# A change to a kernel

A Trainium2 kernel in Tile for eight cores. Each change is traced through the code before it is run; then its result is given, and at the end why.

## The inputs

From the reference program:

~~~python
kernel_name = 'mk_seq_preln_d1_jaxref_r8_f9361c'
~~~

The reference program's inputs, by name, type and shape, before any split over the cores:

~~~text
L0_attn_hidden_states: bfloat16 [4, 512, 512]
L0_attn_q_weight: bfloat16 [512, 512]
L0_attn_q_scale: bfloat16 [512]
L0_attn_k_weight: bfloat16 [128, 512]
L0_attn_k_scale: bfloat16 [128]
L0_attn_v_weight: bfloat16 [128, 512]
L0_attn_v_scale: bfloat16 [128]
L0_attn_o_weight: bfloat16 [512, 512]
L0_attn_o_scale: bfloat16 [512]
L0_ffn_w1: bfloat16 [1792, 512]
L0_ffn_mean_w1: bfloat16 [1792, 512]
L0_ffn_w2: bfloat16 [512, 1792]
L0_ffn_mean_w2: bfloat16 [512, 1792]
L0_ffn_w3: bfloat16 [1792, 512]
L0_ffn_mean_w3: bfloat16 [1792, 512]
~~~

## The kernel

This version passes the check below.

~~~python
from contextlib import ExitStack
import concourse.bass as bass
from concourse import masks, mybir
AX = ("core_a", "core_b", "hbm")
G8 = [list(range(8))]
F32 = mybir.dt.float32
BF = mybir.dt.bfloat16
F16 = mybir.dt.float16
ALU = mybir.AluOpType
ACT = mybir.ActivationFunctionType
X = mybir.AxisListType.X
HID = 512
INTER = 1792
SHI = INTER // 8
MSC = 256.0
TB = 2.0**50
def input_shard_spec():
    return {
        "L0_attn_hidden_states": (("core_a", "core_b"), None, None),
        "L0_attn_o_weight": (AX, None),
        "L0_attn_o_scale": (AX,),
        "L0_ffn_w1": (AX, None),
        "L0_ffn_mean_w1": (AX, None),
        "L0_ffn_w3": (AX, None),
        "L0_ffn_mean_w3": (AX, None),
        "L0_ffn_w2": (AX, None),
        "L0_ffn_mean_w2": (AX, None),
    }
def kernel(tc, ins, outs):
    nc = tc.nc
    out = outs[0]
    A = {k.replace("L0_attn_", "").replace("L0_ffn_", "f_"): v for k, v in ins.items()}
    ENG = mybir.EngineType
    with ExitStack() as es:
        const = es.enter_context(tc.sbuf_pool(name="const", bufs=1))
        wk2 = es.enter_context(tc.sbuf_pool(name="wk2", bufs=2))
        wkp = es.enter_context(tc.sbuf_pool(name="wkp", bufs=10))
        psx = es.enter_context(tc.psum_pool(name="psx", bufs=2))
        psm = es.enter_context(tc.psum_pool(name="psm", bufs=3))
        pss = es.enter_context(tc.psum_pool(name="pss", bufs=1))
        es.enter_context(tc.manual_schedule(engines={ENG.PE, ENG.Activation, ENG.DVE, ENG.Pool, ENG.SP}))
        x = A["hidden_states"]
        x_all = const.tile([128, 4, HID], BF, name="x_all")
        wn = const.tile([128, 6, HID], BF, name="wn")
        xv = x[0].rearrange("(t p) f -> p t f", p=128)
        qv = A["q_weight"][:, :].rearrange("(t p) f -> p t f", p=128)
        scb = const.tile([128, 8], BF, name="scb")
        nc.sync.dma_start(out=x_all[:, 0:2, :], in_=xv[:, 0:2, :])
        nc.scalar.dma_start(out=wn[:, 4, :], in_=A["k_weight"][:, :])
        nc.sync.dma_start(out=x_all[:, 2:4, :], in_=xv[:, 2:4, :])
        nc.sync.dma_start(out=wn[:, 0:2, :], in_=qv[:, 0:2, :])
        nc.scalar.dma_start(out=scb[:, 4:5], in_=A["k_scale"][:].rearrange("(p o) -> p o", o=1))
        nc.sync.dma_start(out=scb[:, 0:4], in_=A["q_scale"][:].rearrange("(t p) -> p t", p=128))
        nc.sync.dma_start(out=wn[:, 2:4, :], in_=qv[:, 2:4, :])
        fw = const.tile([112, 2, 2, HID], BF, name="fw")
        fm = const.tile([112, 2, 2, HID], BF, name="fm")
        for w, nm in ((0, "1"), (1, "3")):
            nc.sync.dma_start(out=fw[:, w, :, :], in_=A["f_w" + nm][:, :].rearrange("(c p) f -> p c f", p=112))
            nc.sync.dma_start(out=fm[:, w, :, :], in_=A["f_mean_w" + nm][:, :].rearrange("(c p) f -> p c f", p=112))
        fw2 = const.tile([128, 896], BF, name="fw2")
        fm2 = const.tile([128, 896], BF, name="fm2")
        nc.sync.dma_start(out=fw2[:], in_=A["f_w2"][:, :].rearrange("h (two f) -> (h two) f", two=2))
        nc.sync.dma_start(out=fm2[:], in_=A["f_mean_w2"][:, :].rearrange("h (two f) -> (h two) f", two=2))
        nc.sync.dma_start(out=wn[:, 5, :], in_=A["v_weight"][:, :])
        nc.sync.dma_start(out=scb[:, 5:6], in_=A["v_scale"][:].rearrange("(p o) -> p o", o=1))
        wo = const.tile([64, HID], BF, name="wo")
        nc.sync.dma_start(out=wo[:], in_=A["o_weight"][:, :])
        nc.sync.dma_start(out=scb[:64, 6:7], in_=A["o_scale"][:].rearrange("(p o) -> p o", o=1))
        wz = const.tile([128, 512], BF, name="wz")
        nc.vector.memset(wz[:].bitcast(F32), 0.0)
        half = const.tile([128, 1], F32, name="half")
        nc.vector.memset(half[:], -0.5)
        selq = const.tile([128, 2, 4, 4, 32], F16, name="selq")
        nc.vector.memset(selq[:].rearrange("p t r j s -> p (t r j s)").bitcast(F32), 0.0)
        selk = const.tile([128, 8, 32], F16, name="selk")
        nc.vector.memset(selk[:].rearrange("p g s -> p (g s)").bitcast(F32), 0.0)
        mpads = []
        for i in range(4):
            mp = const.tile([128, 4, 128], BF, name=f"mpad{i}")
            nc.vector.memset(mp[:].rearrange("p r s -> p (r s)").bitcast(F32), 0.0)
            mpads.append(mp)
        pid = nc.vector.partition_id()
        dume = const.tile([128, 1], F32, name="dume")
        nc.scalar.activation(out=dume[:], in_=half[:], func=ACT.Exp)
        id16 = const.tile([128, 128], F16, name="id16")
        masks.make_identity(nc, id16[:])
        WqT = const.tile([128, 2, 4, 4, 4, 32], F16, name="WqT")
        WkT = const.tile([128, 4, 8, 32], F16, name="WkT")
        nc.gpsimd.memset(WkT[:].rearrange("p k g s -> p (k g) s")[:, :, 16:32].bitcast(F32), 0.0)
        nc.gpsimd.memset(WqT[:].rearrange("p a k r j s -> p (a k r j) s")[:, :, 16:32].bitcast(F32), 0.0)
        idb = const.tile([128, 128], BF, name="idb")
        nc.vector.tensor_copy(out=idb[:], in_=id16[:])
        kb = const.tile([128, 1], F32, name="kb")
        idr = id16[:].rearrange("p (j s) -> p j s", s=32)
        nc.vector.tensor_reduce(out=kb[:], in_=idr[:, :, 16:17], axis=mybir.AxisListType.XY, op=ALU.add)
        nc.vector.tensor_scalar(out=kb[:], in0=kb[:], scalar1=MSC, scalar2=None, op0=ALU.mult)
        nc.vector.tensor_copy(out=selk[:, :, 0:16], in_=id16[:].rearrange("p (g s) -> p g s", s=16))
        for tp in range(2):
            for jl in range(2):
                nc.vector.tensor_copy(out=selq[:, tp, :, 2 * tp + jl, 0:16],
                                      in_=id16[:, jl * 64:(jl + 1) * 64].rearrange("p (r s) -> p r s", s=16))
        for i in range(6):
            wps = psx.tile([128, 512], F32, name="wps", tag="ex")
            nc.tensor.matmul(wps[:], lhsT=wz[:, 0:128], rhs=wz[:], start=True, stop=True)
        xnT = const.tile([128, 4, 512], F16, name="xnT")
        asum = const.tile([128, 8], F32, name="asum")
        cs = const.tile([128, 8], F32, name="cs")
        ch = const.tile([128, 8], F16, name="ch")
        WvT = const.tile([128, 4, 128], F16, name="WvT")
        def stats(xt, nm):
            st = wk2.tile([128, 6], F32, name="st" + nm)
            nc.vector.bn_stats(out=st[:], in_=xt)
            return st
        def rstd2(sts, nm):
            n = len(sts)
            mv = wk2.tile([128, n, 2], F32, name="mv" + nm)
            for i, st in enumerate(sts):
                nc.vector.bn_aggr(out=mv[:, i, :], in_=st[:])
            ve = wk2.tile([128, n], F32, name="ve" + nm)
            nc.vector.tensor_scalar(out=ve[:], in0=mv[:, :, 1], scalar1=1e-5, scalar2=None, op0=ALU.add)
            rs = wk2.tile([128, n], F32, name="rs" + nm)
            nc.gpsimd.tensor_tensor(out=rs[:], in0=ve[:], in1=half[:].to_broadcast([128, n]), op=ALU.pow)
            return mv, rs
        def wabs(t):
            src, n = (wn[:, t, :], 128) if t < 6 else (wo[:], 64)
            junk = wk2.tile([128, HID], BF, name="junk")
            nc.scalar.activation(out=junk[:n], in_=src, func=ACT.Abs, accum_out=asum[:n, t:t + 1])
        def wscale(lo, hi, n=128):
            nc.vector.scalar_tensor_tensor(out=cs[:n, lo:hi], in0=asum[:n, lo:hi], scalar=HID * 1e-8,
                                           in1=scb[:n, lo:hi], op0=ALU.max, op1=ALU.mult)
        idp = idb[:].rearrange("p (j r s) -> p r j s", j=2, r=4)
        def wtrans(t):
            if t == 4:
                tp = psx.tile([128, 4, 128], BF, name="wtp", tag="ex")
                for k in range(4):
                    nc.tensor.transpose(tp[:, k, :], wn[:, t, k * 128:(k + 1) * 128], idb[:])
                nc.scalar.activation(out=WkT[:].rearrange("p k g s -> p (k g) s")[:, :, 0:16],
                                     in_=tp[:].rearrange("p k (e s) -> p (k e) s", s=16), func=ACT.Sign)
            else:
                tp = psx.tile([128, 4, 4, 2, 16], F32, name="wtq", tag="ex")
                for k in range(4):
                    nc.tensor.matmul(tp[:, k], lhsT=wn[:, t, k * 128:(k + 1) * 128], rhs=idp, start=True, stop=True)
                j0 = 2 * (t % 2)
                nc.scalar.activation(out=WqT[:, t // 2].rearrange("p k r j s -> p (k r) j s")[:, :, j0:j0 + 2, 0:16],
                                     in_=tp[:].rearrange("p k r j s -> p (k r) j s"), func=ACT.Sign)
        sgs, Ds = {}, {}
        def wsg(t, dt):
            n = 128 if t < 6 else 64
            src = wn[:, t, :] if t < 6 else wo[:]
            wabs(t)
            sg = const.tile([128, HID], dt, name=f"sg{t}")
            nc.scalar.activation(out=sg[:n], in_=src, func=ACT.Sign)
            sgs[t] = sg
        def wD(t, dt):
            n = 128 if t < 6 else 64
            wscale(t, t + 1, n)
            D = const.tile([128, 128], dt, name=f"D{t}")
            idt = idb if dt == BF else id16
            nc.vector.tensor_scalar(out=D[:n, :n], in0=idt[:n, :n], scalar1=cs[:n, t:t + 1], scalar2=1.0 / HID,
                                    op0=ALU.mult, op1=ALU.mult)
            Ds[t] = D
        def wT(t, dst):
            n = 128 if t < 6 else 64
            tp = psm.tile([128, 4, n], F32, name=f"dtp{t}", tag="mx")
            for k in range(4):
                nc.tensor.matmul(tp[:, k, :], lhsT=sgs[t][:n, k * 128:(k + 1) * 128], rhs=Ds[t][:n, :n], start=True,
                                 stop=True)
            nc.scalar.copy(out=dst[:], in_=tp[:])
        cqk = const.tile([128, 2, 4], F32, name="cqk")
        ckp = const.tile([128, 2], F32, name="ckp")
        def kscale():
            wscale(4, 5)
            nc.vector.tensor_scalar(out=ch[:, 4:5], in0=cs[:, 4:5], scalar1=1.0 / HID, scalar2=None, op0=ALU.mult)
            ps = psm.tile([128, 2], F32, name="ckps", tag="mx")
            for a in range(2):
                nc.tensor.matmul(ps[:, a:a + 1], lhsT=selk[:, 4 * a:4 * a + 4, :].rearrange("p g s -> p (g s)"),
                                 rhs=ch[:, 4:5], start=True, stop=True)
            nc.vector.tensor_copy(out=ckp[:], in_=ps[:])
        def qsc_a(a):
            wscale(2 * a, 2 * a + 2)
            nc.vector.tensor_scalar(out=ch[:, 2 * a:2 * a + 2], in0=cs[:, 2 * a:2 * a + 2], scalar1=1.0 / HID, scalar2=None,
                                    op0=ALU.mult)
        def qsc_b(a):
            ps = psm.tile([128, 4], F32, name="cqps", tag="mx")
            for r in range(4):
                for tp in range(2):
                    nc.tensor.matmul(ps[:, r:r + 1], lhsT=selq[:, tp, r].rearrange("p j s -> p (j s)"),
                                     rhs=ch[:, 2 * a + tp:2 * a + tp + 1], start=tp == 0, stop=tp == 1)
            nc.vector.tensor_scalar(out=cqk[:, a, :], in0=ps[:], scalar1=0.25, scalar2=ckp[:, a:a + 1],
                                    op0=ALU.mult, op1=ALU.mult)
        def xnorm(t, mv, rs, i):
            xn = wk2.tile([128, HID], F16, name="xn")
            nc.vector.tensor_scalar(out=xn[:], in0=x_all[:, t, :], scalar1=mv[:, i, 0:1], scalar2=rs[:, i:i + 1],
                                    op0=ALU.subtract, op1=ALU.mult)
            return xn
        def xtrans(t, xn):
            tp = psm.tile([128, 4, 128], F16, name="tp", tag="mx")
            for k in range(4):
                nc.tensor.transpose(tp[:, k, :], xn[:, k * 128:(k + 1) * 128], id16[:])
            return tp
        def xevac(t, tp, act):
            dst = xnT[:, :, t * 128:(t + 1) * 128]
            if act:
                nc.scalar.copy(out=dst, in_=tp[:])
            else:
                nc.vector.tensor_copy(out=dst, in_=tp[:])
        KT = const.tile([128, 2, 512], F16, name="KT")
        KTm = const.tile([128, 2, 4, 512], F16, name="KTm")
        for a in range(2):
            nc.gpsimd.memset(KTm[:, a].rearrange("p j k -> p (j k)").bitcast(F32), 0.0)
        JO = (2, 3, 0, 1)
        def kproj(a, h, pool, tag):
            ps = pool.tile([128, 256], F32, name="kps", tag=tag)
            c = slice(h * 256, (h + 1) * 256)
            for k in range(4):
                nc.tensor.matmul(ps[:], lhsT=WkT[:, k, 4 * a:4 * a + 4, :].rearrange("p j s -> p (j s)"),
                                 rhs=xnT[:, k, c], start=k == 0, stop=k == 3)
            return ps
        def kevac0(h, ps):
            c = slice(h * 256, (h + 1) * 256)
            for j in JO:
                g = slice(32 * j, 32 * j + 32)
                if h == 0:
                    nc.scalar.activation(out=KTm[g, 0, j, c], in_=ps[g, :], func=ACT.Identity, bias=kb[g])
                else:
                    nc.vector.tensor_scalar(out=KTm[g, 0, j, c], in0=ps[g, :], scalar1=kb[g], scalar2=None, op0=ALU.add)
        kt1 = const.tile([128, 512], F16, name="kt1")
        def kevac1(h, ps):
            nc.scalar.activation(out=kt1[:, h * 256:(h + 1) * 256], in_=ps[:], func=ACT.Identity, bias=kb[:])
        def kmask1():
            for j in JO:
                g = slice(32 * j, 32 * j + 32)
                nc.gpsimd.tensor_copy(out=KTm[g, 1, j, :], in_=kt1[g, :])
        QT = const.tile([128, 2, 4, 256], F16, name="QT")
        xo = const.tile([128, 4, 256], F16, name="xo")
        def qproj(a, r, pool, tag):
            ps = pool.tile([128, 256], F32, name="qps", tag=tag)
            for k in range(4):
                nc.tensor.matmul(ps[:], lhsT=WqT[:, a, k, r].rearrange("p j s -> p (j s)"), rhs=xo[:, k, :],
                                 start=k == 0, stop=k == 3)
            nc.scalar.activation(out=QT[:, a, r, :], in_=ps[:], func=ACT.Copy, scale=cqk[:, a, r:r + 1])
        V = const.tile([128, 4, 8, 17], BF, name="V")
        vps = {}
        def vproj(pool, tag, ts):
            if ts[0] == 0:
                vpt = pool.tile([128, 4, 128], F32, name="vps", tag=tag)
                vps[0] = vpt
            ps = vps[0]
            for t in ts:
                for k in range(4):
                    nc.tensor.matmul(ps[:, t, :], lhsT=xnT[:, k, t * 128:(t + 1) * 128], rhs=WvT[:, k, :],
                                     start=k == 0, stop=k == 3)
            if ts[-1] == 3:
                nc.scalar.copy(out=V[:, :, :, 0:16], in_=ps[:].rearrange("p t (g d) -> p t g d", d=16))
        def warm(n):
            for i in range(n):
                wps = psm.tile([128, 512], F32, name="wps2", tag="mx")
                nc.tensor.matmul(wps[:], lhsT=wz[:, 0:128], rhs=wz[:], start=True, stop=True)
        wabs(4)
        wtrans(4)
        warm(2)
        s0 = stats(x_all[:, 0, :], "a")
        s1 = stats(x_all[:, 1, :], "b")
        mv0, rs0 = rstd2([s0, s1], "a")
        s2 = stats(x_all[:, 2, :], "a")
        s3 = stats(x_all[:, 3, :], "b")
        mv1, rs1 = rstd2([s2, s3], "a")
        wtrans(0)
        warm(2)
        wabs(0)
        wabs(1)
        xn0 = xnorm(0, mv0, rs0, 0)
        xn1 = xnorm(1, mv0, rs0, 1)
        tp0 = xtrans(0, xn0)
        tp1 = xtrans(1, xn1)
        xevac(0, tp0, True)
        xevac(1, tp1, True)
        wtrans(1)
        kscale()
        xn2 = xnorm(2, mv1, rs1, 0)
        xn3 = xnorm(3, mv1, rs1, 1)
        tp2 = xtrans(2, xn2)
        tp3 = xtrans(3, xn3)
        xevac(2, tp2, False)
        xevac(3, tp3, True)
        k0 = kproj(0, 0, psx, "ex")
        k1 = kproj(0, 1, psm, "mx")
        wtrans(2)
        nc.vector.tensor_copy(out=xo[:], in_=xnT[:, :, bass.ds((pid % 2) * 256, 256)])
        qsc_a(0)
        kevac0(1, k1)
        kevac0(0, k0)
        qsc_b(0)
        qproj(0, 0, psm, "mx")
        qproj(0, 1, psm, "mx")
        wabs(2)
        W13 = const.tile([128, 8, INTER], BF, name="W13")
        W2 = const.tile([128, 8, 14, 64], BF, name="W2")
        Wo = const.tile([128, 8, 4, 64], BF, name="Wo")
        sW13 = const.tile([128, 8, SHI], BF, name="sW13")
        sW2 = const.tile([128, 14, 64], BF, name="sW2")
        sWo = const.tile([128, 4, 64], BF, name="sWo")
        every = const.tile([128, 8, 4], F32, name="every")
        d = const.tile([112, 2, 2, HID], BF, name="d")
        d2 = const.tile([128, 896], BF, name="d2")
        co = const.tile([128, 4], F32, name="co")
        sd = const.tile([112, 2, 2, HID], BF, name="sd")
        sd2 = const.tile([128, 896], BF, name="sd2")
        nco = const.tile([128, 4], F32, name="nco")
        flat = lambda ap: ap.rearrange("p c f -> p (c f)")
        ones = const.tile([128, 128], F32, name="ones")
        nc.gpsimd.memset(ones[:], 1.0)
        part = const.tile([128, 4], F32, name="part")
        nc.gpsimd.memset(part[:], 0.0)
        nc.gpsimd.memset(V[:, :, :, 16:17], 1.0)
        def fp_d(w):
            a, b, o, t = (fw[:, w], fm[:, w], d[:, w], sd[:, w]) if w < 2 else (fw2[:], fm2[:], d2[:], sd2[:])
            nc.gpsimd.tensor_tensor(out=o, in0=a, in1=b, op=ALU.subtract)
            nc.gpsimd.tensor_scalar(out=t, in0=o, scalar1=TB, scalar2=TB, op0=ALU.mult, op1=ALU.mult)
        for w in range(3):
            fp_d(w)
        pidg = nc.gpsimd.partition_id()
        x_own = const.tile([128, 2, HID], BF, name="x_own")
        def xown():
            nc.gpsimd.tensor_copy(out=x_own[:], in_=x_all[:, bass.ds((pidg % 2) * 2, 2), :])
        def fp_abs(w):
            jf = wk2.tile([128, 1024], BF, name="junkf")
            if w < 2:
                nc.scalar.activation(out=jf[:112, :], in_=flat(d[:, w]), func=ACT.Abs, accum_out=part[:112, w:w + 1])
            else:
                nc.scalar.activation(out=jf[:, :896], in_=d2[:], func=ACT.Abs, accum_out=part[:, 2:3])
        def fp_x():
            with tc.collective(replica_groups=G8, shared_outs=[every[:]], sems=1) as cc:
                (s0,) = cc.sems
                inc = cc.remote_dma_broadcast_einops(every[:], part[:], remote_sem=s0, repeat="R p f -> S p R f")
                cc.wait_inc(s0, inc, acquire=[every[:]])
        def fp_coef():
            tot = const.tile([128, 4], F32, name="tot")
            nc.vector.tensor_reduce(out=tot[:], in_=every[:].rearrange("p r f -> p f r"), axis=X, op=ALU.add)
            cps = psm.tile([128, 4], F32, name="cps", tag="mx")
            nc.tensor.matmul(cps[:], lhsT=ones[:], rhs=tot[:], start=True, stop=True)
            nc.vector.tensor_scalar(out=co[:], in0=cps[:], scalar1=1.0 / (HID * INTER), scalar2=None, op0=ALU.mult)
            nc.vector.tensor_scalar(out=nco[:], in0=co[:], scalar1=-1.0, scalar2=None, op0=ALU.mult)
        def fp_mix(w):
            n = 112 if w < 2 else 128
            t, b = (flat(sd[:, w]), flat(fm[:, w])) if w < 2 else (sd2[:], fm2[:])
            nc.vector.tensor_scalar(out=t, in0=t, scalar1=co[:n, w:w + 1], scalar2=nco[:n, w:w + 1], op0=ALU.min,
                                    op1=ALU.max)
            nc.gpsimd.tensor_tensor(out=t, in0=t, in1=b, op=ALU.add)
        def fp_w(w, b):
            tp = psm.tile([128, 2, SHI], BF, name="ftp", tag="mx")
            for kl in range(2):
                k = 2 * b + kl
                for c in range(2):
                    nc.tensor.transpose(tp[:, kl, c * 112:(c + 1) * 112], sd[:, w, c, k * 128:(k + 1) * 128],
                                        idb[:112, :112])
            nc.scalar.copy(out=sW13[:, w * 4 + 2 * b:w * 4 + 2 * b + 2, :], in_=tp[:])
        def fp_w2(lo, hi):
            tp = psm.tile([128, hi - lo, 128], BF, name="ftp2", tag="mx")
            for c in range(lo, hi):
                nc.tensor.transpose(tp[:, c - lo, :], sd2[:, c * 128:(c + 1) * 128], idb[:])
            nc.scalar.activation(out=sW2[:].rearrange("p (two c) h -> p two c h", two=2)[:, :, lo:hi, :],
                                 in_=tp[:].rearrange("p c (h two) -> p two c h", two=2), func=ACT.Copy, scale=0.5)
        def fp_gather():
            with tc.collective(replica_groups=G8, shared_outs=[W13[:], W2[:], Wo[:]], sems=3) as cc:
                s0, s1, s2 = cc.sems
                i2 = cc.remote_dma_broadcast_einops(Wo[:].rearrange("p r k h -> p r (k h)"),
                                                    sWo[:].rearrange("p k h -> p (k h)"), remote_sem=s2,
                                                    repeat="R p f -> S p R f")
                i0 = cc.remote_dma_broadcast_einops(W13[:], sW13[:], remote_sem=s0, repeat="R p k i -> S p k (R i)")
                i1 = cc.remote_dma_broadcast_einops(W2[:].rearrange("p r t h -> p r (t h)"),
                                                    sW2[:].rearrange("p t h -> p (t h)"), remote_sem=s1,
                                                    repeat="R p f -> S p R f")
                cc.wait_inc(s2, i2, acquire=[Wo[:]])
                cc.wait_inc(s0, i0, acquire=[W13[:]])
                cc.wait_inc(s1, i1, acquire=[W2[:]])
        Q2 = {}
        units = [(0, 0), (0, 1), (1, 0), (1, 1)]
        MX = 5
        def M(step):
            qt, a = units[step // 8]
            i = step % 4
            r = (step % 8) // 4 * 2 + i // 2
            jp = 1 - i % 2
            mp = mpads[qt * 2 + a]
            if step < MX:
                ps2 = psx.tile([128, 2, 512], F32, name="mps2", tag="ex")
            for jl in range(2):
                j = 2 * jp + jl
                if step < MX:
                    ps = ps2[:, jl, :]
                else:
                    ps1 = psm.tile([128, 512], F32, name="mps", tag="mx")
                    ps = ps1[:]
                if False:
                    g = slice(32 * j, 32 * j + 16)
                    nc.tensor.matmul(ps, lhsT=QT[g, a, r, qt * 128:(qt + 1) * 128], rhs=KTm[g, a, j, :], start=True, stop=True)
                else:
                    nc.tensor.matmul(ps, lhsT=QT[:, a, r, qt * 128:(qt + 1) * 128], rhs=KTm[:, a, j, :], start=True,
                                     stop=True)
                if step >= MX:
                    nc.vector.tensor_reduce(out=mp[:, r, 32 * j + 16:32 * j + 17], in_=ps, axis=X, op=ALU.max,
                                            negate=True)
            if step < MX:
                mo = mp[:, r, :].rearrange("p (j s) -> p j s", s=32)[:, 2 * jp:2 * jp + 2, 16]
                nc.vector.tensor_reduce(out=mo, in_=ps2[:], axis=X, op=ALU.max, negate=True)
        def T(hu):
            qt, a = units[hu // 2]
            rh = hu % 2
            mp = mpads[qt * 2 + a]
            mst = psx.tile([128, 2, 128], BF, name="mst", tag="ex")
            for rl in range(2):
                nc.tensor.transpose(mst[:, rl, :], mp[:, 2 * rh + rl, :], idb[:])
            q2 = wk2.tile([128, 2, 128], F16, name="q2")
            nc.vector.scalar_tensor_tensor(out=q2[:], in0=mst[:], scalar=1.0 / MSC,
                                           in1=QT[:, a, 2 * rh:2 * rh + 2, qt * 128:(qt + 1) * 128], op0=ALU.mult,
                                           op1=ALU.add)
            Q2[hu] = q2
        attn, PT, PVt = {}, {}, {}
        def E(e):
            hu = e // 4
            a = units[hu // 2][1]
            ktp, jp = e % 4 // 2, e % 2
            q2 = Q2[hu]
            ps = psx.tile([128, 2, 2, 256], F32, name="sps", tag="ex")
            for ktl in range(2):
                for jl in range(2):
                    j, kt = 2 * jp + jl, 2 * ktp + ktl
                    if False:
                        g = slice(32 * j, 32 * j + 17)
                        nc.tensor.matmul(ps[:, jl, ktl, :], lhsT=KTm[g, a, j, kt * 128:(kt + 1) * 128], rhs=q2[g],
                                         start=True, stop=True)
                    else:
                        nc.tensor.matmul(ps[:, jl, ktl, :], lhsT=KTm[:, a, j, kt * 128:(kt + 1) * 128], rhs=q2[:],
                                         start=True, stop=True)
            p = wkp.tile([128, 2, 2, 2, 128], BF, name="p")
            nc.scalar.activation(out=p[:], in_=ps[:].rearrange("p j k (r q) -> p j k r q", r=2), func=ACT.Exp)
            PT[hu, jp, ktp] = p
        def PV(hu, j):
            a = units[hu // 2][1]
            jp, jl = j // 2, j % 2
            if j == 0:
                pvn = pss.tile([128, 8, 17], F32, name="pv", tag="pv")
                PVt[hu] = pvn
            pv = PVt[hu]
            for rl in range(2):
                for kt in range(4):
                    nc.tensor.matmul(pv[:, j * 2 + rl, :], lhsT=PT[hu, jp, kt // 2][:, jl, kt % 2, rl, :],
                                     rhs=V[:, kt, 4 * a + j, :], start=kt == 0, stop=kt == 3)
        def norm(hu):
            qt, a = units[hu // 2]
            rh = hu % 2
            if qt not in attn:
                atn = wk2.tile([128, HID], BF, name="attn")
                attn[qt] = atn
            at, pv = attn[qt], PVt[hu]
            rec = wk2.tile([128, 8, 1], F32, name="rec")
            nc.vector.reciprocal(out=rec[:], in_=pv[:, :, 16:17])
            ov = at[:, a * 256:a * 256 + 256].rearrange("p (j r d) -> p j r d", r=4, d=16)[:, :, 2 * rh:2 * rh + 2, :]
            nc.vector.tensor_tensor(out=ov, in0=pv[:, :, 0:16].rearrange("p (j r) d -> p j r d", r=2),
                                    in1=rec[:].rearrange("p (j r) o -> p j r o", r=2).to_broadcast([128, 4, 2, 16]),
                                    op=ALU.mult)
        X1, HT, GG, AT, YP = {}, {}, {}, {}, {}
        def tail_a(qt, ks):
            at = attn[qt]
            if ks[0] == 0:
                atn = wk2.tile([128, 4, 128], BF, name="atT")
                AT[qt] = atn
            tp = psm.tile([128, len(ks), 128], BF, name="ttp", tag="mx")
            for i, k in enumerate(ks):
                nc.tensor.transpose(tp[:, i, :], at[:, k * 128:(k + 1) * 128], idb[:])
            nc.scalar.copy(out=AT[qt][:, ks[0]:ks[-1] + 1, :], in_=tp[:])
        def tail_y(qt, ks):
            if ks[0] == 0:
                ypt = psm.tile([128, 8, 64], F32, name="yp", tag="mx")
                YP[qt] = ypt
                nc.tensor.matmul(ypt[:].rearrange("p r h -> p (r h)"), lhsT=idb[:], rhs=x_own[:, qt, :], start=True,
                                 stop=False)
            for k in ks:
                nc.tensor.matmul(YP[qt][:], lhsT=AT[qt][:, k, :], rhs=Wo[:, :, k, :], start=False, stop=k == 3)
        def tail_b(qt):
            yp = YP[qt][:].rearrange("p r h -> p (r h)")
            mv, rs = rstd2([stats(yp, "c")], "c")
            x1 = wk2.tile([128, HID], F32, name="x1")
            nc.scalar.copy(out=x1[:], in_=yp)
            X1[qt] = x1
            return mv, rs
        def tail_c(qt, mv, rs):
            h = wk2.tile([128, HID], BF, name="h")
            nc.vector.tensor_scalar(out=h[:], in0=X1[qt][:], scalar1=mv[:, 0, 0:1], scalar2=rs[:, 0:1],
                                    op0=ALU.subtract, op1=ALU.mult)
            tp = psm.tile([128, 4, 128], BF, name="ttp", tag="mx")
            for k in range(4):
                nc.tensor.transpose(tp[:, k, :], h[:, k * 128:(k + 1) * 128], idb[:])
            hT = wk2.tile([128, 4, 128], BF, name="hT")
            nc.scalar.copy(out=hT[:], in_=tp[:])
            HT[qt] = hT
            G = wk2.tile([128, 14, 128], BF, name="G")
            GG[qt] = G
        def ffn(qt, m):
            hT, G = HT[qt], GG[qt]
            ps = psm.tile([128, 2, 2, 128], F32, name="gu", tag="mx")
            for w in range(2):
                for ml in range(2):
                    it = 2 * m + ml
                    for k in range(4):
                        nc.tensor.matmul(ps[:, w, ml, :], lhsT=W13[:, w * 4 + k, it * 128:(it + 1) * 128],
                                         rhs=hT[:, k, :], start=k == 0, stop=k == 3)
            th = wk2.tile([128, 2, 128], BF, name="th")
            nc.scalar.activation(out=th[:], in_=ps[:, 0], func=ACT.Tanh, scale=0.5)
            sg = wk2.tile([128, 2, 128], F32, name="sgt")
            nc.vector.scalar_tensor_tensor(out=sg[:], in0=th[:], scalar=1.0, in1=ps[:, 0], op0=ALU.add, op1=ALU.mult)
            nc.vector.tensor_tensor(out=G[:, 2 * m:2 * m + 2, :], in0=sg[:], in1=ps[:, 1], op=ALU.mult)
        FO = {}
        def fin_mm(its):
            if its[0] == 0:
                fon = psm.tile([128, 8, 64], F32, name="fo", tag="mx")
                FO[0] = fon
            for it in its:
                nc.tensor.matmul(FO[0][:], lhsT=GG[0][:, it, :], rhs=W2[:, :, it, :], start=it == 0, stop=it == 13)
        of = out[:, :, :].rearrange("b (hf qt q) f -> qt q (b hf) f", hf=2, qt=2)
        def send(qt, o, c0, n):
            oal = const.tile([128, 8, n], BF, name=f"oall{qt}_{c0}")
            with tc.collective(replica_groups=G8, shared_outs=[oal[:]], sems=1) as cc:
                (s0,) = cc.sems
                inc = cc.remote_dma_broadcast_einops(oal[:], o[:], remote_sem=s0, repeat="R p f -> S p R f")
                cc.wait_inc(s0, inc, acquire=[oal[:]])
            nc.sync.dma_start(out=of[qt, :, :, c0:c0 + n], in_=oal[:])
        def fin_out():
            o = const.tile([128, HID], BF, name="o0")
            nc.vector.tensor_tensor(out=o[:], in0=FO[0][:].rearrange("p r h -> p (r h)"), in1=X1[0][:], op=ALU.add)
            send(0, o, 0, HID)
        def fin_parts(parts):
            c0 = 0
            for n in parts:
                fo = psm.tile([128, n // 64, 64], F32, name="foh", tag="mx")
                for it in range(14):
                    nc.tensor.matmul(fo[:], lhsT=GG[1][:, it, :], rhs=W2[:, c0 // 64:(c0 + n) // 64, it, :], start=it == 0,
                                     stop=it == 13)
                o = const.tile([128, n], BF, name=f"oh{c0}")
                nc.vector.tensor_tensor(out=o[:], in0=fo[:].rearrange("p r h -> p (r h)"),
                                        in1=X1[1][:, c0:c0 + n], op=ALU.add)
                send(1, o, c0, n)
                c0 += n
        rest, mr = {}, {}
        LAG = 6
        F = {}
        def at_step(st, *fs):
            F.setdefault(st, []).extend(fs)
        def stash(dct, key, fn):
            dct[key] = fn()
        def k1p(h):
            kevac1(h, kproj(1, h, psm, "mx"))
        at_step(0, lambda: qproj(0, 2, psm, "mx"), lambda: wtrans(3), lambda: wabs(3))
        at_step(1, lambda: qproj(0, 3, psm, "mx"), lambda: qsc_a(1), lambda: k1p(0), lambda: fp_abs(0))
        at_step(2, lambda: k1p(1), lambda: fp_abs(1), lambda: qsc_b(1), kmask1, xown)
        at_step(3, lambda: qproj(1, 0, psm, "mx"), lambda: fp_abs(2), fp_x)
        at_step(4, lambda: qproj(1, 1, psm, "mx"), lambda: wsg(5, F16))
        at_step(5, lambda: wD(5, F16), lambda: wT(5, WvT))
        at_step(6, lambda: vproj(psm, "mx", (0, 1)))
        at_step(7, lambda: vproj(psm, "mx", (2, 3)))
        at_step(8, lambda: qproj(1, 2, psm, "mx"), fp_coef)
        at_step(9, lambda: qproj(1, 3, psm, "mx"), lambda: fp_mix(0))
        at_step(10, lambda: wsg(6, BF), lambda: fp_mix(1))
        at_step(11, lambda: wD(6, BF), lambda: fp_mix(2))
        at_step(12, lambda: fp_w(0, 0))
        at_step(13, lambda: fp_w(0, 1))
        at_step(14, lambda: fp_w(1, 0))
        at_step(15, lambda: fp_w(1, 1))
        at_step(16, lambda: wT(6, sWo))
        at_step(17, lambda: fp_w2(0, 4))
        at_step(18, lambda: fp_w2(4, 7), fp_gather)
        for hu in range(8):
            o = 4 * hu + LAG
            at_step(o + 4, lambda hu=hu: PV(hu, 0), lambda hu=hu: PV(hu, 1))
            at_step(o + 5, lambda hu=hu: PV(hu, 2), lambda hu=hu: PV(hu, 3))
            at_step(o + 6, lambda hu=hu: norm(hu))
        at_step(25, lambda: tail_a(0, (0, 1, 2, 3)))
        at_step(26, lambda: tail_y(0, (0, 1)))
        at_step(27, lambda: tail_y(0, (2, 3)), lambda: stash(mr, 0, lambda: tail_b(0)))
        at_step(29, lambda: tail_c(0, *mr[0]))
        at_step(32, lambda: ffn(0, 0), lambda: ffn(0, 1))
        at_step(34, lambda: ffn(0, 2))
        at_step(35, lambda: ffn(0, 3))
        at_step(37, lambda: ffn(0, 4))
        at_step(38, lambda: tail_a(1, (0, 1)), lambda: tail_y(1, (0, 1)))
        at_step(39, lambda: ffn(0, 5), lambda: ffn(0, 6))
        at_step(42, lambda: fin_mm(range(0, 2)), lambda: tail_a(1, (2, 3)), lambda: fin_mm(range(2, 4)),
                lambda: tail_y(1, (2, 3)),
                lambda: stash(mr, 1, lambda: tail_b(1)),
                lambda: fin_mm(range(4, 14)), lambda: tail_c(1, *mr[1]), lambda: fin_out())
        for m in range(7):
            at_step(46, lambda m=m: ffn(1, m))
        at_step(47, lambda: fin_parts((256, 256)))
        for st in range(48):
            if st < 32:
                M(st)
            if 0 <= st - LAG < 32:
                E(st - LAG)
            if st % 4 == 0 and 4 <= st <= 32:
                T(st // 4 - 1)
            for f in F.get(st, []):
                f()
~~~

## The check

Each version is built for the chip and then run in the instruction-level simulator with its race detector on. The run must end, and the outputs must be finite and agree with the reference within bounds. A version can fail by a data race, a semaphore race, a deadlock, NaN or inf, wrong values, a read of memory that it has not written, or a refusal by the build. The simulator fills memory that was never written with NaN and refuses most reads of bytes that still belong to an earlier tile. Tile gives a tile its slot at its first write; tiles of one tag take their slots in the order in which the code first writes them, while other ready work may be reordered; a deadlock over slots is found when the kernel is built. The race detector takes semaphore waits and drains, with what follows from them, as order. Queue order serves between TensorE's matmuls and transposes, except in the row-tile case below; on another engine it does not order a compute instruction's write after an earlier compute instruction's read, whatever the distance. It also counts as data races, when nothing orders them, two engines on one PSUM bank and 32-partition quadrant, reads included; two matmuls from different row tiles of one tiling mode into one bank and quadrant; and two Pool instructions in which different Q7 cores both read or both write the same 16 partitions, the cores being counted from each operand's start partition. A wait on an engine's compute instruction covers its earlier compute instructions. Most reads of SBUF or PSUM bytes last written under another tensor's name are refused, padding included.

## Change 1, to the kernel above

~~~diff
--- before.py
+++ after.py
@@ -36,7 +36,8 @@
         wk2 = es.enter_context(tc.sbuf_pool(name="wk2", bufs=2))
         wkp = es.enter_context(tc.sbuf_pool(name="wkp", bufs=10))
         psx = es.enter_context(tc.psum_pool(name="psx", bufs=2))
-        psm = es.enter_context(tc.psum_pool(name="psm", bufs=3))
+        pmm = es.enter_context(tc.psum_pool(name="pmm", bufs=2))
+        psm = es.enter_context(tc.psum_pool(name="psm", bufs=1))
         pss = es.enter_context(tc.psum_pool(name="pss", bufs=1))
         es.enter_context(tc.manual_schedule(engines={ENG.PE, ENG.Activation, ENG.DVE, ENG.Pool, ENG.SP}))
         x = A["hidden_states"]
@@ -194,7 +195,7 @@
                                     op0=ALU.subtract, op1=ALU.mult)
             return xn
         def xtrans(t, xn):
-            tp = psm.tile([128, 4, 128], F16, name="tp", tag="mx")
+            tp = pmm.tile([128, 4, 128], F16, name="tp", tag="mm")
             for k in range(4):
                 nc.tensor.transpose(tp[:, k, :], xn[:, k * 128:(k + 1) * 128], id16[:])
             return tp
@@ -292,7 +293,7 @@
         kevac0(0, k0)
         qsc_b(0)
         qproj(0, 0, psm, "mx")
-        qproj(0, 1, psm, "mx")
+        qproj(0, 1, psx, "ex")
         wabs(2)
         W13 = const.tile([128, 8, INTER], BF, name="W13")
         W2 = const.tile([128, 8, 14, 64], BF, name="W2")
@@ -334,9 +335,10 @@
                 (s0,) = cc.sems
                 inc = cc.remote_dma_broadcast_einops(every[:], part[:], remote_sem=s0, repeat="R p f -> S p R f")
                 cc.wait_inc(s0, inc, acquire=[every[:]])
+        tot = const.tile([128, 4], F32, name="tot")
+        def fp_tot():
+            nc.vector.tensor_reduce(out=tot[:], in_=every[:].rearrange("p r f -> p f r"), axis=X, op=ALU.add)
         def fp_coef():
-            tot = const.tile([128, 4], F32, name="tot")
-            nc.vector.tensor_reduce(out=tot[:], in_=every[:].rearrange("p r f -> p f r"), axis=X, op=ALU.add)
             cps = psm.tile([128, 4], F32, name="cps", tag="mx")
             nc.tensor.matmul(cps[:], lhsT=ones[:], rhs=tot[:], start=True, stop=True)
             nc.vector.tensor_scalar(out=co[:], in0=cps[:], scalar1=1.0 / (HID * INTER), scalar2=None, op0=ALU.mult)
@@ -376,34 +378,23 @@
                 cc.wait_inc(s1, i1, acquire=[W2[:]])
         Q2 = {}
         units = [(0, 0), (0, 1), (1, 0), (1, 1)]
-        MX = 5
         def M(step):
             qt, a = units[step // 8]
             i = step % 4
             r = (step % 8) // 4 * 2 + i // 2
             jp = 1 - i % 2
             mp = mpads[qt * 2 + a]
-            if step < MX:
-                ps2 = psx.tile([128, 2, 512], F32, name="mps2", tag="ex")
             for jl in range(2):
                 j = 2 * jp + jl
-                if step < MX:
-                    ps = ps2[:, jl, :]
-                else:
-                    ps1 = psm.tile([128, 512], F32, name="mps", tag="mx")
-                    ps = ps1[:]
+                ps = pmm.tile([128, 512], F32, name="mps", tag="mm")
                 if False:
                     g = slice(32 * j, 32 * j + 16)
-                    nc.tensor.matmul(ps, lhsT=QT[g, a, r, qt * 128:(qt + 1) * 128], rhs=KTm[g, a, j, :], start=True, stop=True)
+                    nc.tensor.matmul(ps[:], lhsT=QT[g, a, r, qt * 128:(qt + 1) * 128], rhs=KTm[g, a, j, :], start=True,
+                                     stop=True)
                 else:
-                    nc.tensor.matmul(ps, lhsT=QT[:, a, r, qt * 128:(qt + 1) * 128], rhs=KTm[:, a, j, :], start=True,
+                    nc.tensor.matmul(ps[:], lhsT=QT[:, a, r, qt * 128:(qt + 1) * 128], rhs=KTm[:, a, j, :], start=True,
                                      stop=True)
-                if step >= MX:
-                    nc.vector.tensor_reduce(out=mp[:, r, 32 * j + 16:32 * j + 17], in_=ps, axis=X, op=ALU.max,
-                                            negate=True)
-            if step < MX:
-                mo = mp[:, r, :].rearrange("p (j s) -> p j s", s=32)[:, 2 * jp:2 * jp + 2, 16]
-                nc.vector.tensor_reduce(out=mo, in_=ps2[:], axis=X, op=ALU.max, negate=True)
+                nc.vector.tensor_reduce(out=mp[:, r, 32 * j + 16:32 * j + 17], in_=ps[:], axis=X, op=ALU.max, negate=True)
         def T(hu):
             qt, a = units[hu // 2]
             rh = hu % 2
@@ -499,7 +490,7 @@
             GG[qt] = G
         def ffn(qt, m):
             hT, G = HT[qt], GG[qt]
-            ps = psm.tile([128, 2, 2, 128], F32, name="gu", tag="mx")
+            ps = pmm.tile([128, 2, 2, 128], F32, name="gu", tag="mm")
             for w in range(2):
                 for ml in range(2):
                     it = 2 * m + ml
@@ -514,7 +505,7 @@
         FO = {}
         def fin_mm(its):
             if its[0] == 0:
-                fon = psm.tile([128, 8, 64], F32, name="fo", tag="mx")
+                fon = pss.tile([128, 8, 64], F32, name="fo", tag="pv")
                 FO[0] = fon
             for it in its:
                 nc.tensor.matmul(FO[0][:], lhsT=GG[0][:, it, :], rhs=W2[:, :, it, :], start=it == 0, stop=it == 13)
@@ -533,7 +524,7 @@
         def fin_parts(parts):
             c0 = 0
             for n in parts:
-                fo = psm.tile([128, n // 64, 64], F32, name="foh", tag="mx")
+                fo = pmm.tile([128, n // 64, 64], F32, name="foh", tag="mm")
                 for it in range(14):
                     nc.tensor.matmul(fo[:], lhsT=GG[1][:, it, :], rhs=W2[:, c0 // 64:(c0 + n) // 64, it, :], start=it == 0,
                                      stop=it == 13)
@@ -552,24 +543,25 @@
         def k1p(h):
             kevac1(h, kproj(1, h, psm, "mx"))
         at_step(0, lambda: qproj(0, 2, psm, "mx"), lambda: wtrans(3), lambda: wabs(3))
-        at_step(1, lambda: qproj(0, 3, psm, "mx"), lambda: qsc_a(1), lambda: k1p(0), lambda: fp_abs(0))
-        at_step(2, lambda: k1p(1), lambda: fp_abs(1), lambda: qsc_b(1), kmask1, xown)
-        at_step(3, lambda: qproj(1, 0, psm, "mx"), lambda: fp_abs(2), fp_x)
+        at_step(1, lambda: qproj(0, 3, psx, "ex"), lambda: qsc_a(1), lambda: k1p(0), lambda: fp_abs(0))
+        at_step(2, lambda: k1p(1), lambda: qsc_b(1), lambda: fp_abs(1), kmask1, xown)
+        at_step(3, lambda: qproj(1, 0, psx, "ex"), lambda: fp_abs(2), fp_x)
         at_step(4, lambda: qproj(1, 1, psm, "mx"), lambda: wsg(5, F16))
-        at_step(5, lambda: wD(5, F16), lambda: wT(5, WvT))
-        at_step(6, lambda: vproj(psm, "mx", (0, 1)))
-        at_step(7, lambda: vproj(psm, "mx", (2, 3)))
-        at_step(8, lambda: qproj(1, 2, psm, "mx"), fp_coef)
-        at_step(9, lambda: qproj(1, 3, psm, "mx"), lambda: fp_mix(0))
-        at_step(10, lambda: wsg(6, BF), lambda: fp_mix(1))
-        at_step(11, lambda: wD(6, BF), lambda: fp_mix(2))
-        at_step(12, lambda: fp_w(0, 0))
-        at_step(13, lambda: fp_w(0, 1))
-        at_step(14, lambda: fp_w(1, 0))
-        at_step(15, lambda: fp_w(1, 1))
-        at_step(16, lambda: wT(6, sWo))
-        at_step(17, lambda: fp_w2(0, 4))
-        at_step(18, lambda: fp_w2(4, 7), fp_gather)
+        at_step(5, lambda: qproj(1, 2, psm, "mx"))
+        at_step(6, lambda: qproj(1, 3, psm, "mx"), lambda: wD(5, F16))
+        at_step(7, lambda: wT(5, WvT))
+        at_step(8, lambda: vproj(psm, "mx", (0, 1)), fp_tot)
+        at_step(9, lambda: vproj(psm, "mx", (2, 3)))
+        at_step(10, fp_coef, lambda: fp_mix(0))
+        at_step(11, lambda: wsg(6, BF), lambda: fp_mix(1))
+        at_step(12, lambda: fp_mix(2))
+        at_step(13, lambda: fp_w(0, 0), lambda: wD(6, BF))
+        at_step(14, lambda: fp_w(0, 1))
+        at_step(15, lambda: wT(6, sWo))
+        at_step(16, lambda: fp_w(1, 0))
+        at_step(17, lambda: fp_w(1, 1))
+        at_step(18, lambda: fp_w2(0, 4))
+        at_step(19, lambda: fp_w2(4, 7), fp_gather)
         for hu in range(8):
             o = 4 * hu + LAG
             at_step(o + 4, lambda hu=hu: PV(hu, 0), lambda hu=hu: PV(hu, 1))
~~~

### Trace

1. Hunks in diff order.
- Pools: `psm` drops from bufs=3 to bufs=1; a new `pmm` pool has bufs=2.
- `xtrans`: its tile moves to `pmm`, tag "mm".
- Preamble: `qproj(0, 1, ...)` moves to `psx`, tag "ex".
- `fp_coef`: `tot` and its reduce split off into `fp_tot`.
- `M`: the two-bank `mps2` path is gone; every step takes two one-bank `pmm` tiles.
- `ffn`: `gu` moves to `pmm`.
- `fin_mm`: `fo` moves to `pss`, tag "pv".
- `fin_parts`: `foh` moves to `pmm`.
- Schedule: steps 1 to 19 are rearranged; lines from `for hu in range(8)` on are unchanged.

2. Does PSUM still fit? The largest "ex" tile is `sps`, [128,2,2,256] F32 = 4096 bytes, two banks. So `psx` is 2 × 2 = 4 banks, `pmm` 2 × 1 (`mps`, `gu` and `foh` are at most 2048 bytes), `psm` 1 (`yp`, `vps`, `dtp` are 2048 bytes at most), `pss` 1 (`fo` is 8 × 64 × 4 = 2048). The total is 8, and the Trainium skill's PSUM page gives 8 banks of 2 KiB per partition. It fits exactly.

3. `xtrans`: `tp0` and `tp1` take both "mm" slots, then both `xevac` calls free them. `tp2` and `tp3` follow in the same way. Each evacuation precedes in code the next tile that needs its slot. No trouble there.

4. Preamble on one `psm` slot. `ckps` is written by `kscale` and read by `nc.vector.tensor_copy(out=ckp[:], in_=ps[:])` at once. Then `k1 = kproj(0, 1, psm, "mx")` holds the slot until `kevac0(1, k1)`. In between come `wtrans(2)`, which is in `psx`, and `qsc_a(0)`, which has no PSUM tile. `qsc_b(0)` takes `cqps` only after both evacuations in code. On "ex", `k0` holds one slot and `wtrans(2)` uses the other; `qproj(0, 1, psx, "ex")` comes after `kevac0(0, k0)`. This closes.

5. `fp_tot` at step 8: is `every` written by then? `fp_x` at step 3 holds `cc.wait_inc(s0, inc, acquire=[every[:]])`, five steps earlier in code. `tot` is written at step 8 and read by the matmul in `fp_coef` at step 10. `co` and `nco` come from that call, and `fp_mix(0)` is next in the same list. Closed.

6. `M` by hand. Step 0: i=0, r=0, jp=1, so j=2 and 3; each tile is one matmul, then one reduce into `mp[:, r, 32 * j + 16:32 * j + 17]`, columns 80 and 112. Step 16: qt=1, a=0, r=0. Step 31: i=3, r=3, jp=0, j=0 and 1. Two slots alternate, and each reader directly follows its writer in code. The reduce writes one column per (r, j), as the removed `mo` did for two.

7. Are the moved projections early enough? M(4) needs r=2 (step 0), M(6) needs r=3 (step 1). M(8) needs a=1, r=0 (step 3); M(10) r=1 (step 4); M(12) r=2 (step 5); M(14) r=3 (step 6). All are earlier. `kmask1` at step 2 precedes M(8).

8. Is V ready? `wsg(5)` runs at 4, `wD(5)` at 6, `wT(5, WvT)` at 7, `vproj` at 8 and 9. The first PV is at step 0+6+4 = 10, after the copy to `V` at step 9. The `vps` tile keeps the only "mx" slot from 8 to 9; step 8's remaining call is `fp_tot` and step 9 starts with M and E, none of them in `psm`. Closed.

9. Weight path: mixes run at 10, 11 and 12; `fp_w(0, *)` at 13 and 14, `wT(6, sWo)` at 15 after `wD(6, BF)` at 13, `fp_w(1, *)` at 16 and 17, `fp_w2` at 18 and 19, then `fp_gather`. Every source precedes its reader, and each "mx" tile is evacuated inside its own function.

10. `fo` in `pss`: the last `pv` is hu=7, with PV at steps 38 and 39 and `norm(7)` at 40. `fo` is first written at 42 and read by `fin_out` at the end of that step. No PV follows. Closed.

11. Does any `psm` tile outlive its function in the tail? For qt=0: `tail_a(0, (0, 1, 2, 3))` at 25 writes and evacuates `ttp`. `tail_y(0, (0, 1))` at 26 takes `yp`; `tail_y(0, (2, 3))` and `tail_b(0)` at 27 finish with it. No other "mx" tile falls between, because AT[0] is complete beforehand. `tail_c` at 29 then gets the slot.

12. For qt=1 the call is split: `at_step(38, lambda: tail_a(1, (0, 1)), lambda: tail_y(1, (0, 1)))`. The `ttp` of step 38 is copied out and released; then `ypt = psm.tile([128, 8, 64], F32, name="yp", tag="mx")` gets its first write from the `x_own` matmul and takes the only slot. Two accumulating matmuls for k=0 and 1 follow. Steps 39 to 41 do not finish `yp`.

13. Step 42 runs `fin_mm(range(0, 2))`, then `tail_a(1, (2, 3))`. The latter makes `tp = psm.tile([128, len(ks), 128], BF, name="ttp", tag="mx")` and writes it with `nc.tensor.transpose`. With bufs=1 that write must wait for release of `yp`. The release depends on all accessors of `yp`: the k=2 and 3 matmuls in `tail_y(1, (2, 3))`, and the reads in `tail_b(1)`.

14. Could those accessors go first? `nc.tensor.matmul(YP[qt][:], lhsT=AT[qt][:, k, :], ...)` for k=2 and 3 reads `AT[1][:, 2:4, :]`, which `nc.scalar.copy(out=AT[qt][:, ks[0]:ks[-1] + 1, :], in_=tp[:])` writes from the blocked `ttp`. So even a freed order does not help: `ttp` needs the slot of `yp`, `yp` needs AT, AT needs `ttp`. Also, at step 42 `tail_a` precedes `tail_y` in the order of the code. Do the two tiles really share a slot? Both lines name `psm` and tag "mx", no hunk touches either, and `psm` now has `bufs=1`. With three slots the second `ttp` had two others to use. The cycle is closed.

15. Remaining: `ffn` and `foh` use "mm" with every reader in the same call; `fin_parts` sends each part before the next tile. Nothing else found.

16. The forecast is a slot deadlock. It does not depend on timing, since the cycle is in the data dependences, and a slot deadlock is found at build, ahead of any simulated race or value. No space or operand refusal was found that would come earlier.

Verdict before the run: it deadlocks (chance of passing: 2 in 100).

### Result

The version deadlocked.

~~~text
concourse.bass_interp.DeadlockException: Deadlock detected!
Tile ttp_1506 (needed by I-1507, InstMatmult from kernel.py::462) is waiting for a slot of tag 'mx' of pool 'psm' (bufs=1); all of that tag's slots are held by yp_1436.
If the tiles on a line above must be live at the same time, raise bufs= for their tag or give some of them another tag.
Core 0, ins I-1508, InstMatmult from kernel.py::462 deadlocked waiting for instruction I-1507, InstMatmult from kernel.py::462 to start in instruction I-1508
Core 0, ins I-1509, InstTensorCopy from kernel.py::463 deadlocked waiting for instruction I-1507, InstMatmult from kernel.py::462 to complete in instruction I-1509
Core 0, ins I-1509, InstTensorCopy from kernel.py::463 deadlocked waiting for instruction I-1508, InstMatmult from kernel.py::462 to complete in instruction I-1509
Core 0, ins I-1510, InstMatmult from kernel.py::511 deadlocked waiting for instruction I-1508, InstMatmult from kernel.py::462 to start in instruction I-1510
Core 0, ins I-1511, InstMatmult from kernel.py::511 deadlocked waiting for instruction I-1510, InstMatmult from kernel.py::511 to start in instruction I-1511
Core 0, ins I-1512, InstMatmult from kernel.py::471 deadlocked waiting for instruction I-1509, InstTensorCopy from kernel.py::463 to complete in instruction I-1512
Core 0, ins I-1512, InstMatmult from kernel.py::471 deadlocked waiting for instruction I-1511, InstMatmult from kernel.py::511 to start in instruction I-1512
Core 0, ins I-1513, InstMatmult from kernel.py::471 deadlocked waiting for instruction I-1509, InstTensorCopy from kernel.py::463 to complete in instruction I-1513
Core 0, ins I-1513, InstMatmult from kernel.py::471 deadlocked waiting for instruction I-1512, InstMatmult from kernel.py::471 to start in instruction I-1513
Core 0, ins I-1515, InstBNStats from kernel.py::113 deadlocked waiting for instruction I-1513, InstMatmu
~~~

## Trying a fix

Steps 13 and 14 found this fault: `ttp_1506`, written by I-1507, is the `ttp` of `tail_a(1, (2, 3))`, and `yp_1436` the `yp` held since step 38. Moving the `tail_a` tile to `psx` frees it from that slot and keeps the early `yp` sums.

~~~diff
--- before.py
+++ after.py
@@ -458,5 +458,5 @@
                 atn = wk2.tile([128, 4, 128], BF, name="atT")
                 AT[qt] = atn
-            tp = psm.tile([128, len(ks), 128], BF, name="ttp", tag="mx")
+            tp = psx.tile([128, len(ks), 128], BF, name="ttp", tag="ex")
             for i, k in enumerate(ks):
                 nc.tensor.transpose(tp[:, i, :], at[:, k * 128:(k + 1) * 128], idb[:])
~~~

The last `sps` is written and read at step 37, so at 42 `psx` has a free slot, AT is completed, and `yp` can finish before `tail_c` asks for "mx". At step 25 the tile joins the "ex" rotation and is evacuated in its own call. Its 1024 bytes fit a 4096-byte slot, so PSUM stays at 8 banks. The remaining risk is a race or value fault of the rearranged schedule that the build failure hid; the orders recounted show none. Chance of passing: 92 in 100.

The patched version passed the check.

The pass confirms that the patch cures the fault and shows no further one; it was not run on a chip. The rest of the change is kept. The patch gives up some separation: for qt=0, `ttp` now takes a turn in tag "ex" among the `sps` tiles at step 25, though only qt=1 needed it. Another place to mend is the schedule: `tail_y(1, (0, 1))` could move behind `tail_a(1, (2, 3))` at step 42, untried.

## Why change 1 failed

The deciding rule is that tiles of one tag share the `bufs` slots of their pool, and that a slot is free again only after all accessors of its tile. It comes from the description of Tile. Before the change `bufs=3` protected these lines: at step 42 `yp` and `fo` held two slots of "mx", and the third was left for the second `ttp`.

On a chip. The build stops while the instructions are being ordered, so no program exists and nothing reaches a chip.

The trace in hindsight. The forecast was right, and by the true cause; steps 12 to 14 decided it. One remark in step 14 is false, without bearing on the forecast: with three slots the second `ttp` had one other slot to use, not two, because in the kernel before the change `fo` also had tag "mx" in `psm` and was first written by `fin_mm(range(0, 2))`, ahead of that `ttp`. The bank total of 4 + 2 + 1 + 1 = 8 recounts. The patched version's pass settles for the check the doubts closed on the way, including `fo` in `pss`, the early projections and the moved weight path, since the patch touches none of those lines. The cycle was read from printed lines alone.

To carry over. When the slots of a tag are cut, list at each first write of a tile the earlier tiles of that tag that still have uses to come, reads included. If they fill `bufs` and none of them can be finished until that write has run, as for the open accumulator here, the build deadlocks.
